# A change to a kernel

A Trainium2 kernel in raw Bass. Each change is traced through the code before it is run; then its result is given, and at the end why.

## The inputs

The reference program's inputs, by name, type and shape:

~~~text
x: float32 [4, 512, 512]
ctx_512: float32 [4, 512, 128]
L0_xattn_W0: float32 [8, 128, 64]
L0_xattn_a_self0: float32 [8, 64]
L0_xattn_a_neigh0: float32 [8, 64]
L0_xattn_b0: float32 [8, 64]
L0_xattn_W1: float32 [8, 512, 64]
L0_xattn_a_self1: float32 [8, 64]
L0_xattn_a_neigh1: float32 [8, 64]
L0_xattn_b1: float32 [8, 64]
L0_ffn_gate_w: float32 [8, 512]
L0_ffn_gate_proj: float32 [8, 352, 512]
L0_ffn_up_proj: float32 [8, 352, 512]
L0_ffn_down_proj: float32 [8, 512, 352]
L1_xattn_W_k: float32 [128, 128]
L1_xattn_b_k: float32 [128]
L1_xattn_ln_gamma: float32 [512]
L1_xattn_ln_beta: float32 [512]
L1_ffn_w_gate: float32 [512, 2048]
L1_ffn_w_up: float32 [512, 2048]
L1_ffn_w_down: float32 [2048, 512]
~~~

## The kernel

This version passes the check below. Parts that the changes do not touch are left out, as marked.

~~~python
from contextlib import ExitStack
import concourse.bass as bass
from concourse import mybir
F32 = mybir.dt.float32
F32R = mybir.dt.float32r
BF16 = mybir.dt.bfloat16
I32 = mybir.dt.int32
ALU = mybir.AluOpType
ACT = mybir.ActivationFunctionType
AX = mybir.AxisListType
P = 128
B, N, D = 4, 512, 512
T = B * N // P
TB = N // P
DC = D // P
CTX = 128
H, FO = 8, 64
E, FE = 8, 352
RE = -(-FE // P)
I = 2048
Q, RQ = I // (4 * P), 4
UNITS = Q * B
ORDER = [(b, (q - b) % Q) for b in range(B) for q in range(Q)]
# ... lines 24 to 30 stand in the diff
SLOPE = 0.2
MASK = 1e10
GAP_MIN = 65536.0
# ... lines 34 to 40 left out
def load_expert(sp, rt, dram, e, gate_up=True, down=True):
    at = slice(e, e + 1) if isinstance(e, int) else bass.ds(e, 1)
    for d in range(DC if gate_up else 0):
# ... lines 44 to 50 left out
        self.eng, self.sem, self.n = eng, sem, 0
# ... lines 52 to 59 left out
class Norm:
    def __init__(self, tag, sb, sem, X, ident, negh, banks, buffers=2, order=None, xn=None):
        self.order = order or [t % len(banks) for t in range(T)]
# ... lines 63 to 113 left out
    def dve_norm(self, eng, t):
# ... lines 115 to 118 left out
        eng.tensor_scalar(self.xn[:, t % self.nb, :], self.X[:, t, :], self.mv[:, t, 0:1], self.rstd[:, t:t + 1],
                          ALU.subtract, ALU.mult).then_inc(self.xn_ready, 1)
# ... lines 121 to 123 left out
        before = [n for n in range(t) if self.order[n] == self.order[t]]
# ... lines 125 to 129 left out
    def act_hi(self, eng, t, hi):
        eng.wait_ge(self.turned, t + 1)
        eng.copy(hi, self.bank(t).rearrange("p (d n) -> p d n", d=DC)).then_inc(self.hi_done, 1)
    def dve_lo(self, eng, t, hi, lo):
        eng.wait_ge(self.hi_done, t + 1)
        eng.tensor_tensor(lo, self.bank(t).rearrange("p (d n) -> p d n", d=DC), hi.bitcast(F32),
                          ALU.subtract).then_inc(self.lo_done, 1)
class Logits:
    XN, BANKS = 8, 3
    def __init__(self, sb, sem, outer, dram, x_t, turn_banks, GS, LT):
        self.dram, self.rt, self.X, self.ident, self.negh = dram, outer["route"], outer["X"], outer["ident"], outer["negh"]
# ... lines 141 to 209 left out
    def act_copy(self, act, t):
        out, bank = self.turned_tile(act, t)
        act.copy(out, bank).then_inc(self.x_copied[t // TB], 1)
# ... lines 213 to 231 left out
class Rank:
# ... lines 233 to 310 left out
    def dve_choose(self, chain, c):
# ... lines 312 to 321 left out
        dve.tensor_tensor(lg[:, s, :], lg[:, s, :], self.lmax[:, s].unsqueeze(2).broadcast_to([P, TB, E]),
                          ALU.subtract).then_inc(self.shifted, 1)
# ... lines 324 to 366 left out
        for k, at in ((0, self.low), (1, self.high)):
# ... lines 368 to 371 left out
        for at in (self.low, self.high):
            ins = dve.tensor_tensor(at[:, :, :], at[:, :, :], self.tw[:, :, :], ALU.mult)
        link(ins)
        for k, at in ((0, self.low), (1, self.high)):
# ... lines 376 to 395 left out
        link(dve.tensor_scalar(self.rt["slot"][:, :], self.pos2[:, :, :].rearrange("p t k -> p (t k)"), -1.0, None,
                               ALU.add))
        dve.tensor_scalar(self.at2[:, 0, :], self.rt["slot"][:, :], 7, None, ALU.arith_shift_right)
        link(dve.tensor_scalar(self.at2[:, 1, :], self.rt["slot"][:, :], P - 1, None, ALU.bitwise_and))
# ... lines 400 to 446 left out
def gather_rows(pool, rt, ident, g, b, got, index_ready):
    at = slice(g, g + 1) if isinstance(g, int) else bass.ds(g, 1)
    pool.tensor_copy(rt["index"][b][:, :], rt["token"][:, at]).then_inc(index_ready, 1)
# ... lines 450 to 453 left out
def route_again(nc, outer, dram):
    with ExitStack() as ctx:
        sems = []
        def sb(name, shape, dt=F32):
            return ctx.enter_context(nc.sbuf_tensor("rl_" + name, shape, dt))
        def sem(name):
            sems.append(nc.alloc_semaphore(name="rl_" + name))
            return sems[-1]
# ... lines 462 to 516 left out
def gat_rows(nc, outer, dram):
    X, ident, negh, flag = outer["X"], outer["ident"], outer["negh"], outer["flag"]
    with ExitStack() as ctx:
        def sb(name, shape, dt=F32):
            return ctx.enter_context(nc.sbuf_tensor("g_" + name, shape, dt))
        sems = []
        def sem(name):
            sems.append(nc.alloc_semaphore(name="ga_" + name))
            return sems[-1]
# ... lines 526 to 531 left out
        w_hi = sb("w_hi", [P, 1 + DC, D], F32R)
        w_lo = sb("w_lo", [P, 1 + DC, D], F32R)
# ... lines 534 to 539 left out
        first = sb("first", [P, P], F32R)
# ... lines 541 to 543 left out
        place = sb("place", [P, T], I32)
# ... lines 545 to 592 left out
        with nc.Block() as block:
# ... lines 594 to 742 left out
            def _(act):
                def ctx_hi(b):
                    act.wait_ge(ld_c[b], 16)
                    act.copy(c_hi[:, b, :], c_raw[:, b, :]).then_inc(c_hi_done, 1)
# ... lines 747 to 753 left out
                def hidden_hi(j):
# ... lines 755 to 758 left out
                    act.copy(h_hi[:, b % 2, fc, :], hbuf[:, j % 3, :]).then_inc(h_hi_done, 1)
# ... lines 760 to 777 left out
                def w1_hi(d):
                    act.copy(w_hi[:, 1 + d, :], w_raw[:, 1 + d, :]).then_inc(w_hi_done, 1)
                act.wait_ge(ld_w0, 16)
                act.copy(w_hi[:, 0, :], w_raw[:, 0, :]).then_inc(w_hi_done, 1)
                ctx_hi(0)
                act.wait_ge(first_made, 2)
                act.copy(first[:, :], first_raw[:, :]).then_inc(first_ready, 1)
# ... lines 785 to 796 left out
                act.copy(b1_hi[:, :], b1_row[:, :]).then_inc(b1_hi_done, 1)
# ... lines 798 to 829 left out
            def _(dve):
# ... lines 831 to 839 left out
                def args_of(b):
# ... lines 841 to 847 left out
                    dve.tensor_tensor(place[:, s], place[:, s], place_tile[:, s], ALU.add).then_inc(place_made, 1)
                def ctx_lo(b):
                    dve.wait_ge(c_hi_done, b + 1)
                    dve.tensor_tensor(c_lo[:, b, :], c_raw[:, b, :], c_hi[:, b, :].bitcast(F32),
                                      ALU.subtract).then_inc(c_lo_done, 1)
# ... lines 853 to 864 left out
                def hidden_lo(j):
                    b, fc = divmod(j, DC)
                    dve.wait_ge(h_hi_done, j + 1)
                    dve.tensor_tensor(h_lo[:, b % 2, fc, :], hbuf[:, j % 3, :], h_hi[:, b % 2, fc, :].bitcast(F32),
                                      ALU.subtract).then_inc(h_lo_done, 1)
# ... lines 870 to 893 left out
                def w1_lo(d):
                    dve.wait_ge(w_hi_done, d + 2)
                    dve.tensor_tensor(w_lo[:, 1 + d, :], w_raw[:, 1 + d, :], w_hi[:, 1 + d, :].bitcast(F32),
                                      ALU.subtract).then_inc(w1_lo_done, 1)
                rank.dve_const(chain)
                dve.wait_ge(w_hi_done, 1)
                dve.tensor_tensor(w_lo[:, 0, :], w_raw[:, 0, :], w_hi[:, 0, :].bitcast(F32),
                                  ALU.subtract).then_inc(w0_lo_done, 1)
# ... lines 902 to 917 left out
                dve.tensor_tensor(b1_lo[:, :], b1_row[:, :], b1_hi[:, :].bitcast(F32),
                                  ALU.subtract).then_inc(b1_lo_done, 1)
# ... lines 920 to 990 left out
        self.eng, self.sem, self.per, self.turn, self.n = eng, sem, per, turn, 0
# ... lines 992 to 997 left out
def gat_general(nc, outer, dram):
    X, ident, negh, ps = (outer[k] for k in ("X", "ident", "negh", "ps"))
    with ExitStack() as ctx:
        def sb(name, shape, dt=F32):
            return ctx.enter_context(nc.sbuf_tensor("gg_" + name, shape, dt))
        sems = []
        def sem(name):
            sems.append(nc.alloc_semaphore(name="gg_" + name))
            return sems[-1]
# ... lines 1007 to 1037 left out
        with nc.Block() as block:
# ... lines 1039 to 1060 left out
            def _(pe):
                pe.wait_ge(ld, 16 * 8)
                pe.wait_ge(head_const, 2)
                for layer in range(2):
                    q = L[layer]
                    first, chunks = (0, 1) if layer == 0 else (1, DC)
# ... lines 1067 to 1109 left out
            def _(dve):
# ... lines 1111 to 1118 left out
                for layer in range(2):
                    q = L[layer]
                    src, chunks = (cT, 1) if layer == 0 else (hT, DC)
                    with dve.Fori(0, T) as t:
# ... lines 1123 to 1132 left out
                        dve.sem_inc(q["neigh_ready"], 1)
# ... lines 1134 to 1189 left out
class Units:
    def __init__(self, tag, outer, w, x_hi, x_lo):
        ps = outer["ps"]
        self.w, self.w_hi, self.w_lo, self.x_hi, self.x_lo = [], [], [], x_hi, x_lo
# ... lines 1194 to 1197 left out
        sem = outer["sem"]
        self.store = outer["w_store"].rearrange("t p s (k n) -> t p s k n", k=3)
        self.got_gu, self.got_dn, self.got_last = (
            [sem(f"{tag}{name}{r}") for r in range(RQ)] for name in ("got_gu", "got_dn", "got_last"))
        self.gates, self.products = sem(tag + "gates"), sem(tag + "products")
# ... lines 1203 to 1208 stand in the diff
        return self.GU[(2 * (RQ * n + r) + 1) % 3]
    @staticmethod
    def down_at(n):
        return 0 if n == UNITS - 1 and FIRST[SPLIT[n]] == n else 2
    def acc(self, n, i):
        return self.ACC[(TB * n + i) % 3]
    def add_weights(self, t):
        self.w.append(t)
        self.w_hi.append(t[:, 0])
        self.w_lo.append(t[:, 1])
# ... lines 1219 to 1237 stand in the diff
                pe.wait_ge((self.silu, self.hid_made)[m % 2], m // 2 + 1)
            for d in range(DC):
                w = slice(P * d, P * d + P)
                ins = product3(pe, bank, self.w_hi[r][:, j, w], self.w_lo[r][:, j, w], x_hi[:, d, :], x_lo[:, d, :],
                               d == 0, d == DC - 1)
            ins.then_inc((self.gates, self.products)[j], 1)
# ... lines 1244 to 1253 stand in the diff
            at = slice(P * i, P * i + P)
            for r in range(RQ):
                ins = product3(pe, self.acc(n, i), self.hid_hi[:, r, at], self.hid_lo[:, r, at], self.w_hi[r][:, k, :],
                               self.w_lo[r][:, k, :], r == 0, r == RQ - 1)
            ins.then_inc(self.acc_done, 1)
# ... lines 1259 to 1264 left out
    def dve_hid(self, dve, n, r, sg, out):
        k = RQ * n + r
        dve.wait_ge(self.silu, k + 1)
        dve.wait_ge(self.products, k + 1)
        dve.tensor_tensor(out, sg[:, k % 2, :], self.up_bank(n, r), ALU.mult).then_inc(self.hid_made, 1)
def moe(nc, outer, dram):
    X, ident, ps, sem, rt = (outer[k] for k in ("X", "ident", "ps", "sem", "route"))
    FP = RE * P
    kd = outer["kv"]
    with ExitStack() as ctx:
        def sb(name, shape, dt=F32):
            return ctx.enter_context(nc.sbuf_tensor("m_" + name, shape, dt))
# ... lines 1277 to 1298 left out
        pre, pre_raw = outer["pre"], outer["pre_raw"]
# ... lines 1300 to 1302 left out
        gamma_ld, key_sum, centred, key_scaled = (sem("kv_" + n) for n in ("gamma_ld", "sum", "centred", "scaled"))
        mean = sb("kv_mean", [P, 2])
        pre_ld, pre_kept = ([sem(f"m_pre_{name}{k}") for k in range(n)] for name, n in (("ld", 4), ("kept", 2)))
        pre_hi, pre_lo = sem("m_pre_hi"), sem("m_pre_lo")
        gu_hi, dn_hi, ld_gu, ld_dn = rt["gu_hi"], rt["dn_hi"], rt["ld_gu"], rt["ld_dn"]
        def table(eng, g):
            at = slice(g, g + 1) if isinstance(g, int) else bass.ds(g, 1)
            return eng.value_load(rt["table"][0:1, at], min_val=0, max_val=2 * MORE - 1)
        def number(entry):
            return (entry & (NEXT - 1)).with_bounds(min_val=1, max_val=E)
        def other(entry):
            return bass.ds(entry & 1, 1)
# ... lines 1315 to 1324 stand in the diff
            return first_key[:, part, :] if b == 0 else keys[("hi", "lo")[part]][:, b - 1, :]
        CUT, MAKE, TURN = {29: 0, 30: 1, 31: 2, 32: 3}, {30: 0, 34: 1, 36: 2, 38: 3}, {31: 0, 35: 1, 37: 2}
        def at_key(g, table):
# ... lines 1328 to 1332 left out
        def moe_sync(sp):
            def reload(e1):
                sp.wait_ge(gu_lo, e1 + 1)
                load_expert(sp, rt, dram, e1 + 1, down=False)
                sp.wait_ge(dn_lo, e1 + 1)
                load_expert(sp, rt, dram, e1 + 1, gate_up=False)
            def body(g, j, i):
                k = j % 2
                sp.wait_ge(y_done, g + 2)
                sp.dma_start(rt["y_dram"][(g - 1) * P:g * P, :], y[:, k, :]).then_inc(stored[k], 16)
# ... lines 1343 to 1368 stand in the diff
            sp.dma_start(rt["y_dram"][(REAL - 1) * P:REAL * P, :], y[:, 0, :]).then_inc(stored[0], 16)
        def moe_gpsimd(pool):
            def split_down(e1, at):
# ... lines 1372 to 1384 stand in the diff
                    gather_rows(pool, rt, ident, g + 3, j % 4, got[j % 4], rt["index_ready"])
# ... lines 1386 to 1397 stand in the diff
            last = pool.value_load(rt["last_block"][0:1, 0:1], min_val=FILLED - 1, max_val=REAL - 1)
            for k, count in ((0, 16 * (last >> 1) + 32), (1, 16 * ((last + 1) >> 1) + 16)):
                pool.wait_ge(stored[k], count)
                pool.tensor_tensor(rt["hold"][:, k:k + 1], ident[:, 0:1], ident[:, 0:1], ALU.mult)
            for k in range(2):
                for t in range(TB):
                    j = 2 * t + k
                    pool.indirect_dma_start(out=early["pair"][j], out_offset=None, in_=rt["y_dram"],
                                            in_offset=bass.IndirectOffsetOnAxis(ap=rt["slot"][:, j:j + 1], axis=0)
                                            ).then_inc(early["fetched"][j], 16)
            for n, (t, k) in enumerate(((0, 0), (1, 0), (0, 1), (1, 1), (2, 0), (3, 0))):
# ... lines 1409 to 1416 left out
        def moe_tensor(pe):
            def turn_rows(b, loads):
                pe.wait_ge(got[b], 16 * loads)
# ... lines 1420 to 1446 left out
            def down(g, k, entry):
# ... lines 1448 to 1490 left out
        def moe_scalar(act):
# ... lines 1492 to 1494 left out
            def hidden_hi(g, k):
                act.wait_ge(h_turned, g + 1)
                act.copy(hT_hi[:, k, :, :], HB.rearrange("p (r n) -> p r n", r=RE)).then_inc(h_hi_done, 1)
            def rows_hi(g, k):
                act.wait_ge(x_turned, g + 1)
                act.copy(xT_hi[:, k, :, :], XB.rearrange("p (d n) -> p d n", d=DC)).then_inc(x_hi_done, 1)
            def result(g, k, stores):
                act.wait_ge(down_done, g + 1)
                act.wait_ge(stored[k], 16 * stores)
                act.copy(y[:, k, :], ACC[k]).then_inc(y_done, 1)
            def split(e1, at, ds):
                act.wait_ge(ld_gu, 16 * DC * e1 + 16 * DC)
                for d in ds:
                    act.copy(rt["gu_w_hi"][:, at, d], rt["raw_gu"][:, d].unsqueeze(1)).then_inc(gu_hi, 1)
            def body(g, j, i):
# ... lines 1510 to 1522 left out
                if not is_last(g):
                    rows_hi(g + 1, 1 - k)
# ... lines 1525 to 1536 stand in the diff
                if b >= 1:
                    for k in range(2):
                        act.wait_ge(pre_kept[k], 16 * (CHUNKS // 2))
                    act.wait_ge(kvT_made, b + 1)
                else:
                    act.wait_ge(key_scaled, 1)
                act.copy(key(b, 0)[:, 0:N], kvT(b)).then_inc(kvT_hi_done, 1)
# ... lines 1544 to 1554 stand in the diff
            act.wait_ge(ld_dn, 16 * RE)
            act.copy(rt["dn_w_hi"][:, 0], rt["raw_dn"]).then_inc(dn_hi, 1)
            act_silu(0, 0)
# ... lines 1558 to 1563 left out
        def moe_vector(dve):
            def rows_lo(g, k):
                dve.wait_ge(x_hi_done, g + 1)
                dve.tensor_tensor(xT_lo[:, k, :, :], XB.rearrange("p (d n) -> p d n", d=DC),
                                  xT_hi[:, k, :, :].bitcast(F32), ALU.subtract).then_inc(x_lo_done, 1)
# ... lines 1569 to 1572 left out
            def hidden_lo(g, k):
                dve.wait_ge(h_hi_done, g + 1)
                dve.tensor_tensor(hT_lo[:, k, :, :], HB.rearrange("p (r n) -> p r n", r=RE),
                                  hT_hi[:, k, :, :].bitcast(F32), ALU.subtract).then_inc(h_lo_done, 1)
# ... lines 1577 to 1582 left out
            def make_kvT(b):
                dve.wait_ge(kvT_done, b + 1)
                dve.tensor_scalar(kvT(b), XB, kd["bk"][:, 0:1], None, ALU.add).then_inc(kvT_made, 1)
            def centre_key():
# ... lines 1587 to 1591 left out
                dve.tensor_scalar(kvT(0), kvT(0), mean[:, 1:2], None, ALU.subtract).then_inc(centred, 1)
# ... lines 1593 to 1596 left out
            def kvT_lo(b):
                dve.wait_ge(kvT_hi_done, KEY_ORDER[b])
                dve.tensor_tensor(key(b, 1)[:, 0:N], kvT(b), key(b, 0)[:, 0:N].bitcast(F32), ALU.subtract
                                  ).then_inc(kvT_lo_done, 1)
            def kv_lo(b):
                dve.wait_ge(kv_hi_done, b + 1)
                dve.tensor_tensor(key(b, 1)[:, N:2 * N], XB, key(b, 0)[:, N:2 * N].bitcast(F32), ALU.subtract
                                  ).then_inc(kv_lo_done, 1)
# ... lines 1605 to 1611 stand in the diff
                dve.tensor_tensor(kd["c_lo"][:, s], kd["c_raw"][:, s], kd["c_hi"][:, s].bitcast(F32), ALU.subtract
                                  ).then_inc(kd_lo, 1)
            def split_down(e1, at):
                dve.wait_ge(ld_dn, 16 * RE * e1 + 16 * RE)
                dve.tensor_copy(rt["dn_w_hi"][:, at], rt["raw_dn"].unsqueeze(1)).then_inc(dn_hi, 1)
# ... lines 1617 to 1647 left out
            dve.tensor_tensor(rt["dn_w_lo"][:, 0], rt["raw_dn"], rt["dn_w_hi"][:, 0].bitcast(F32),
                              ALU.subtract).then_inc(dn_lo, 1)
# ... lines 1650 to 1657 left out
class Later:
    HALVES, HN = 6, N // 2
    def __init__(self, sb, outer):
        self.X, self.ident, self.negh, self.rt = (outer[k] for k in ("X", "ident", "negh", "route"))
        self.keys, self.u, sem = outer["keys"], outer["units"], outer["sem"]
# ... lines 1663 to 1676 left out
        self.var_ready, self.rstd_ready, self.xn_ready, self.turned, self.hi_done, self.lo_done = (
            [sem(f"l_{n}{k}") for k in range(2)] for n in ("var", "rstd", "xn", "turned", "hi", "lo"))
        self.o_done, self.o_hi_done, self.o_lo_done = sem("l_o_done"), sem("l_o_hi_done"), sem("l_o_lo_done")
        self.sim_done, self.sim_free, self.svar_ready, self.rs_ready = (
            sem("l_" + n) for n in ("sim_done", "sim_free", "svar_ready", "rs_ready"))
# ... lines 1682 to 1738 left out
    def pe_similar(self, pe, h):
        pe.wait_ge(self.o_lo_done, h + 1)
        for i in range(2):
            s = slice(P * i, P * i + P)
            product3(pe, self.AT[i], self.o_hi[:, s], self.o_lo[:, s], self.keys["hi"][:, h // 2, 0:N],
                     self.keys["lo"][:, h // 2, 0:N], True, True).then_inc(self.sim_done, 1)
# ... lines 1745 to 1750 left out
    def act_hi(self, act, k, h):
        hi = self.halves(h)[k][0]
        for i in range(2):
            act.wait_ge(self.turned[k], 2 * h + i + 1)
            act.copy(hi[:, :, P * i:P * i + P], self.four(self.AT[i])).then_inc(self.hi_done[k], 1)
    def act_o_hi(self, act, h):
        act.wait_ge(self.o_done, h + 1)
        act.copy(self.o_hi[:, :], self.AT[0][:, 0:self.HN]).then_inc(self.o_hi_done, 1)
# ... lines 1759 to 1786 left out
    def dve_lo(self, dve, k, h):
        hi, lo = self.halves(h)[k]
# ... lines 1789 to 1797 left out
    def dve_centre(self, dve, h):
        for i in range(2):
            m = 2 * h + i
            dve.wait_ge(self.sim_done, m + 1)
# ... lines 1802 to 1825 left out
class First:
    HN = N // 2
    def __init__(self, sb, outer, hid, o_parts):
        self.X, self.ident, self.negh, self.rt = (outer[k] for k in ("X", "ident", "negh", "route"))
        self.keys, self.u, self.later, self.early, sem, ps = (outer["keys"], outer["units"], outer["later"],
                                                              outer["early"], outer["sem"], outer["ps"])
# ... lines 1832 to 1834 left out
        self.first = [outer["first_key"][:, part, :] for part in range(2)]
# ... lines 1836 to 1845 left out
        self.var_ready, self.rstd_ready, self.xn_ready, self.turned, self.hi_done, self.lo_done = (
            [sem(f"a_{n}{k}") for k in range(2)] for n in ("var", "rstd", "xn", "turned", "hi", "lo"))
        self.xn_dve, self.tile_added = sem("a_xn_dve"), sem("a_tile_added")
        self.gram_done, self.gram_hi_done, self.gram_lo_done = (sem("a_gram_" + n) for n in ("done", "hi", "lo"))
# ... lines 1850 to 1852 left out
        self.sim_done, self.sim_free, self.svar_ready, self.rs_ready, self.y_ready, self.prob_ready, self.x_added = (
            sem("a_" + n) for n in ("sim_done", "sim_free", "svar", "rs", "y_ready", "prob_ready", "x_added"))
# ... lines 1855 to 1888 left out
    def pe(self, pe):
# ... lines 1890 to 1901 left out
        def context(p):
            hi, lo = self.first
# ... lines 1904 to 1910 left out
        def gram():
            hi, lo = self.first
# ... lines 1913 to 1922 left out
        def similar(t):
            hi, lo = self.first
# ... lines 1925 to 1927 left out
            product3(pe, self.SIM[t % 3], self.o_hi[:, s], self.o_lo[:, s], hi[:, 0:N], lo[:, 0:N], True, True
                     ).then_inc(self.sim_done, 1)
# ... lines 1930 to 1962 left out
        pe.wait_ge(u.got_gu[0], 16)
# ... lines 1964 to 1967 left out
        pe.wait_ge(u.got_gu[1], 16)
# ... lines 1969 to 1971 left out
        gate_up_half(0, 1, 1).then_inc(u.products, 1)
        gate_up_half(1, 0, 1).then_inc(u.gates, 1)
    def act(self, act):
# ... lines 1975 to 1979 left out
        def hi(k, t):
            to = (self.x_hi, u.x_hi[0])[k]
            act.wait_ge(self.turned[k], t + 1)
            act.copy(to[:, :, P * t:P * t + P], self.four(self.TURN[k][t])).then_inc(self.hi_done[k], 1)
        def o_hi(p):
            cols = slice(self.HN * p, self.HN * p + self.HN)
            act.wait_ge(self.o_done, p + 1)
            act.copy(self.o_hi[:, cols], self.OB[p]).then_inc(self.o_hi_done, 1)
            act.wait_ge(self.o_lo_done, p + 1)
            act.copy(self.o[:, cols], self.OB[p]).then_inc(self.o_copied, 1)
# ... lines 1990 to 1994 left out
        act.copy(self.gram[0][:, :], self.GRAM).then_inc(self.gram_hi_done, 1)
# ... lines 1996 to 2005 left out
    def dve(self, dve, chain):
# ... lines 2007 to 2055 left out
        def scores(t):
            dve.wait_ge(self.rs_ready, t // 2 + 1)
            dve.wait_ge(self.sim_done, t + 1)
# ... lines 2059 to 2067 left out
        def norm(k, t):
            out, done = ((self.xn, self.xn_dve), (self.fxn, self.xn_ready[1]))[k]
            dve.wait_ge(self.rstd_ready[k], (3, t // 2 + 1)[k])
            dve.tensor_scalar(out[:, t, :], self.X[:, t, :], self.mv[:, k, t, 0:1], self.rstd[:, k, t:t + 1],
                              ALU.subtract, ALU.mult).then_inc(done, 1)
# ... lines 2073 to 2116 left out
        for name, slot in steps.items():
            plan.setdefault((name, slot), []).append(h)
    return plan
def ffn(nc, outer, dram, out):
    X, ps, sem, rt = (outer[k] for k in ("X", "ps", "sem", "route"))
    HN = N // 2
    with ExitStack() as ctx:
        def sb(name, shape, dt=F32):
            return ctx.enter_context(nc.sbuf_tensor("f_" + name, shape, dt))
# ... lines 2126 to 2135 left out
        first = First(sb, outer, hid, o_parts)
        mag = outer["kv"]["c_raw"][:, 0:2 * N].rearrange("p (r n) -> p r n", r=RQ)
        spare = outer["raw"][:, 6 * D:6 * D + 5 * HN].bitcast(BF16).rearrange("p (k n) -> p k n", k=10)
# ... lines 2139 to 2141 left out
        LAST = UNITS - 1
        plan = later_plan()
        def due(name, slot):
            return plan.get((name, slot), ())
        def starts(n):
            return n < UNITS and FIRST[SPLIT[n]] == n
        def new(n):
            return (SPLIT[n],) if starts(n) else ()
# ... lines 2150 to 2155 stand in the diff
                    sp.wait_ge(u.acc_free, TB * Q * (c + 1))
                    sp.dma_start(out[c], X[:, TB * c:TB * c + TB, :]).then_inc(stored, 16)
            for i in range(TB):
# ... lines 2159 to 2162 left out
        def ffn_gpsimd(pool):
            def slot_work(slot):
                for h in due("centre", slot):
                    later.pool_rs(pool, h)
                for h in due("add1", slot):
                    later.pool_rstd(pool, 0, h)
                for h in due("prob", slot):
                    later.pool_rstd(pool, 1, h)
                for h in due("fetch0", slot):
                    later.fetch(pool, h, 0)
                for h in due("add0", slot):
                    later.fetch(pool, h, 1)
            first.pool(pool)
            for r in range(1, RQ):
                u.fetch_gate_up(pool, 1, r - 1)
                slot_work(r)
# ... lines 2179 to 2191 stand in the diff
                for r in range(RQ):
                    u.fetch_down(pool, s, r)
        def ffn_tensor(pe):
            def slot_work(slot):
                for h in due("turn0", slot):
                    later.pe_turn(pe, 0, h)
                for h in due("context", slot):
                    later.pe_context(pe, h)
                for h in due("similar", slot):
                    later.pe_similar(pe, h)
                for h in due("turn1", slot):
                    later.pe_turn(pe, 1, h)
            first.pe(pe)
# ... lines 2205 to 2207 left out
            for n in range(1, UNITS):
                for r in range(RQ):
                    slot_work(6 * n + r)
                    if r == 0 and n % Q == 0:
                        pe.wait_ge(later.lo_done[1], TB * (n // Q))
# ... lines 2213 to 2221 left out
        def ffn_scalar(act):
# ... lines 2223 to 2229 left out
            def late(slot):
                for h in due("norm0", slot):
                    later.act_norm(act, 0, h)
                for h in due("exp", slot):
                    later.act_exp(act, h)
                for h in due("norm1", slot):
# ... lines 2236 to 2241 left out
            def round_hid(n):
                act.wait_ge(masked, 2 * n + 2)
                if n >= 1:
# ... lines 2245 to 2250 stand in the diff
                u.act_silu(act, 0, r - 1, sg)
                late(r)
            u.act_silu(act, 0, RQ - 1, sg)
# ... lines 2254 to 2256 left out
            for n in range(1, UNITS):
                for r in range(RQ):
                    if 6 * n + r != 6:
                        early(6 * n + r)
                    u.act_silu(act, n, r, sg)
# ... lines 2262 to 2270 stand in the diff
                act.wait_ge(masked, 2 * LAST + k + 1)
                act.wait_ge(u.acc_done, TB * (LAST - 1) + 2 * k + 2)
                act.copy(hid_hi[:, :, half], hid[:, :, half]).then_inc(u.hid_hi_done, 1)
        def ffn_vector(dve):
# ... lines 2275 to 2277 left out
            def pre(slot):
                for h in due("turn0", slot):
                    later.dve_lo(dve, 0, h)
                for h in due("context", slot):
                    later.dve_o_lo(dve, h)
                for h in due("turn1", slot):
# ... lines 2284 to 2324 left out
            def split(n, r):
                dve.wait_ge(u.hid_hi_done, RQ * n + r + 1)
                dve.tensor_tensor(hid_lo[:, r, :], hid[:, r, :], hid_hi[:, r, :].bitcast(F32),
                                  ALU.subtract).then_inc(u.hid_lo_done, 1)
            def split_half(n, k):
                half = slice(HN * k, HN * k + HN)
                dve.wait_ge(u.hid_hi_done, RQ * n + k + 1)
                dve.tensor_tensor(hid_lo[:, :, half], hid[:, :, half], hid_hi[:, :, half].bitcast(F32),
                                  ALU.subtract).then_inc(u.hid_lo_done, 1)
            def evac(n, *tiles):
                for i in tiles:
# ... lines 2336 to 2341 stand in the diff
                pre(r)
                hidden(0, r)
                post(r)
            pre(6)
            keep_two(0, 0)
            keep_two(0, 1)
            for n in range(1, UNITS):
                if n >= 2:
                    pre(6 * n)
# ... lines 2351 to 2353 left out
                    split(n - 1, r)
                post(6 * n)
                for r in range(1, RQ):
# ... lines 2357 to 2362 stand in the diff
                pre(6 * n + 5)
                evac(n - 1, 1, 2)
                if n == LAST:
                    split_half(n, 0)
                keep_two(n, 1)
# ... lines 2368 to 2373 stand in the diff
    with ExitStack() as ctx:
        def sem(name):
            return ctx.enter_context(nc.semaphore(name))
        def sb(name, shape, dt=F32):
            return ctx.enter_context(nc.sbuf_tensor(name, shape, dt))
# ... lines 2379 to 2384 stand in the diff
            "flag": sb("flag", [1, 1], I32),
            "ps": ctx.enter_context(nc.psum_tensor("ps", [P, 8, 512], F32)),
# ... lines 2387 to 2389 left out
        raw = sb("raw", [P, (2 * DC * FE) + RE * D])
        gu, dn = 2 * DC * FE, RE * D
        outer["raw"] = raw
        outer["w_store"] = nc.dram_tensor("w_scratch", (Q * RQ, P, 2, 3 * D), F32, kind="Internal").ap()
        route_ = outer["route"] = {
            "raw_gu": raw[:, 0:gu].rearrange("p (d k f) -> p d k f", d=DC, k=2),
            "raw_dn": raw[:, gu:gu + dn].rearrange("p (r n) -> p r n", r=RE),
            "slot": sb("slot", [P, 2 * T], I32),
# ... lines 2398 to 2408 left out
            "xn_dram": nc.dram_tensor("xn_scratch", (B * N, D), F32, kind="Internal").ap(),
            "y_dram": nc.dram_tensor("y_scratch", (REAL * P, D), F32, kind="Internal").ap(),
# ... lines 2411 to 2413 left out
        outer["gat_arg"] = [nc.dram_tensor(f"gat_arg{b}", (N, 1), I32, kind="Internal").ap() for b in range(B)]
# ... lines 2415 to 2419 left out
        with ExitStack() as kv_inputs, ExitStack() as experts:
            kv = outer["kv"] = {"loaded": sem("kv_loaded"), "hi": sem("kv_hi")}
            for name, shape, dt in (("c_raw", [P, B * N], F32), ("c_hi", [P, B * N], F32R), ("c_lo", [P, B * N], F32R),
                                    ("wk_hi", [P, CTX], F32R), ("wk_lo", [P, CTX], F32R),
                                    ("bk", [P, 1], F32)):
                kv[name] = kv_inputs.enter_context(nc.sbuf_tensor("kv_" + name, shape, dt))
            with ExitStack() as split_only:
# ... lines 2427 to 2433 stand in the diff
            }
            outer["first_key"] = kv_inputs.enter_context(nc.sbuf_tensor("k_first", [P, 2, 2 * N], F32R))
# ... lines 2436 to 2438 left out
            for i, name in enumerate(("nmean", "ve", "rstd")):
                early[name] = small[:, (16 + 2 * i) * TB:(18 + 2 * i) * TB].rearrange("p (k t) -> p k t", k=2)
            early["pair"] = [raw[:, N * j:N * j + N] for j in range(2 * TB)]
            early["fetched"] = [sem(f"a_fetched{j}") for j in range(2 * TB)]
            early["scaled"], early["added"], early["kv_lo_done"] = sem("a_scaled"), sem("a_added"), sem("kv_lo_done")
            for name, shape in (("gu_w", [P, 2, DC, 2, FE]), ("dn_w", [P, 2, RE, D])):
                for part in ("_hi", "_lo"):
                    route_[name + part] = experts.enter_context(nc.sbuf_tensor(name + part, shape, F32R))
# ... lines 2447 to 2470 left out
def kernel(x, ctx_512, L0_xattn_W0, L0_xattn_a_self0, L0_xattn_a_neigh0, L0_xattn_b0, L0_xattn_W1,
# ... lines 2472 to 2506 left out
    in_map, dram = {}, {}
    for name, v in arrays.items():
        in_map["in_" + name] = np.ascontiguousarray(v)
        dram[name] = nc.dram_tensor("in_" + name, v.shape, mybir.dt.from_np(v.dtype), kind="ExternalInput").ap()
# ... lines 2511 to 2514 left out
~~~

## The check

Each version is built for the chip and then run in the instruction-level simulator with its race detector on. The run must end, and the outputs must be finite and agree with the reference within bounds. A version can fail by a data race, a semaphore race, a deadlock, NaN or inf, wrong values, a read of memory that it has not written, or a refusal by the build. The simulator fills memory that was never written with NaN and refuses most reads of bytes that still belong to an earlier tile.

## Change 1, to the kernel above

~~~diff
--- before.py
+++ after.py
@@ -24,7 +24,8 @@
 SPLIT = [sum(ORDER[k][1] != ORDER[k - 1][1] for k in range(1, n + 1)) for n in range(UNITS)]
 FIRST = [SPLIT.index(s) for s in range(SPLIT[-1] + 1)]
 QUARTER = [ORDER[n][1] for n in FIRST]
-CHUNKS, CW = 2 * Q * RQ, 3 * D // 2
+CHUNKS, CW = 2 * RQ * (Q - 1), 3 * D // 2
+FRESH = (Q - 1,)
 EPS = 1e-5
 EPS_ATT = 1e-6
 SCALE = float(D) ** -0.5
@@ -1203,6 +1204,86 @@
         self.silu, self.hid_made = sem(tag + "silu"), sem(tag + "hid_made")
         self.hid_hi_done, self.hid_lo_done = sem(tag + "hid_hi_done"), sem(tag + "hid_lo_done")
         self.acc_done, self.acc_free = sem(tag + "acc_done"), sem(tag + "acc_free")
+        self.raw = outer["dram"]["ffn"]
+        self.stage = [outer["raw"][:, 4 * D:6 * D]] + [outer["fresh_raw"][:, k, :] for k in range(2)]
+        self.raw_got = [sem(f"{tag}raw_got{k}") for k in range(3)]
+        self.raw_hi, self.raw_lo = sem(tag + "raw_hi"), sem(tag + "raw_lo")
+        self.kept_gu, self.kept_dn = ([sem(f"{tag}kept_{name}{r}") for r in range(RQ)] for name in ("gu", "dn"))
+        self.place = {}
+        for n in range(UNITS):
+            for slot in range(1, RQ + 1):
+                for piece in self.pieces(n, slot):
+                    self.place[piece] = len(self.place)
+    @staticmethod
+    def pieces(n, slot):
+        down = (("down", n - 1, slot - 1),) if n - 1 in FRESH and slot <= RQ // 2 else ()
+        gate_up = (("gate_up", n + 1, slot - 1),) if n + 1 in FRESH else ()
+        return down + gate_up
+    def piece_stage(self, piece):
+        return self.stage[self.place[piece] % 3].rearrange("p (k n) -> p k n", k=2)
+    def piece_tiles(self, piece):
+        kind, s, i = piece
+        return ((i, 0), (i, 1)) if kind == "gate_up" else ((2 * i, 2), (2 * i + 1, 2))
+    def load_piece(self, sp, piece):
+        kind, s, i = piece
+        at, t = self.place[piece], RQ * QUARTER[s]
+        if at >= 3:
+            sp.wait_ge(self.raw_lo, at - 2)
+        if kind == "gate_up":
+            sp.dma_start(self.stage[at % 3], self.raw[t + i][:, 0:2 * D]).then_inc(self.raw_got[at % 3], 16)
+        else:
+            sp.dma_start(self.piece_stage(piece), self.raw[t + 2 * i:t + 2 * i + 2, :, 2 * D:3 * D].rearrange("r p n -> p r n")
+                         ).then_inc(self.raw_got[at % 3], 16)
+    def keep_piece(self, sp, piece):
+        kind, s, i = piece
+        t = RQ * QUARTER[s]
+        sp.wait_ge(self.raw_lo, self.place[piece] + 1)
+        if kind == "gate_up":
+            sp.dma_start(self.store[t + i, :, :, 0:2, :], self.w[i][:, :, 0:2, :].bitcast(F32)).then_inc(self.kept_gu[i], 16)
+        else:
+            for r in (2 * i, 2 * i + 1):
+                sp.dma_start(self.store[t + r, :, :, 2, :], self.w[r][:, :, 2, :].bitcast(F32)).then_inc(self.kept_dn[r], 16)
+    def act_piece(self, act, piece):
+        kind, s, i = piece
+        at, stage = self.place[piece], self.piece_stage(piece)
+        act.wait_ge(self.raw_got[at % 3], 16 * (at // 3) + 16)
+        if kind == "gate_up":
+            act.wait_ge(self.products, RQ * (FIRST[s] - 1) + i + 1)
+            act.copy(self.w_hi[i][:, 0:2, :], stage).then_inc(self.raw_hi, 1)
+        else:
+            act.wait_ge(self.acc_done, TB * FIRST[s])
+            for k, r in enumerate((2 * i, 2 * i + 1)):
+                ins = act.copy(self.w_hi[r][:, 2, :], stage[:, k, :])
+            ins.then_inc(self.raw_hi, 1)
+    def dve_piece(self, dve, piece):
+        kind, s, i = piece
+        stage = self.piece_stage(piece)
+        dve.wait_ge(self.raw_hi, self.place[piece] + 1)
+        if kind == "gate_up":
+            dve.tensor_tensor(self.w_lo[i][:, 0:2, :], stage, self.w_hi[i][:, 0:2, :].bitcast(F32), ALU.subtract
+                               ).then_inc(self.raw_lo, 1)
+        else:
+            for k, r in enumerate((2 * i, 2 * i + 1)):
+                ins = dve.tensor_tensor(self.w_lo[r][:, 2, :], stage[:, k, :], self.w_hi[r][:, 2, :].bitcast(F32),
+                                         ALU.subtract)
+            ins.then_inc(self.raw_lo, 1)
+    @staticmethod
+    def loads(s):
+        return s + 1 - sum(f <= s for f in FRESH)
+    def wait_gate_up(self, pe, n, r):
+        s = SPLIT[n]
+        if s in FRESH:
+            pe.wait_ge(self.raw_lo, self.place["gate_up", s, r] + 1)
+        else:
+            pe.wait_ge(self.got_gu[r], 16 * self.loads(s))
+    def wait_down(self, pe, n, r):
+        s = SPLIT[n]
+        if s in FRESH:
+            pe.wait_ge(self.raw_lo, self.place["down", s, r // 2] + 1)
+        elif self.down_at(n) == 2:
+            pe.wait_ge(self.got_dn[r], 16 * self.loads(s))
+        else:
+            pe.wait_ge(self.got_last[r], 16)
     def gate_bank(self, n, r):
         return self.GU[2 * (RQ * n + r) % 3]
     def up_bank(self, n, r):
@@ -1219,19 +1300,23 @@
     def fetch_gate_up(self, pool, s, r):
         if s >= 1:
             pool.wait_ge(self.products, RQ * (FIRST[s] - 1) + r + 1)
+            if s > FRESH[0]:
+                pool.wait_ge(self.kept_gu[r], 16)
         pool.dma_start(self.w[r][:, :, 0:2, :], self.store[RQ * QUARTER[s] + r, :, :, 0:2, :]).then_inc(self.got_gu[r], 16)
     def fetch_down(self, pool, s, r):
         k = self.down_at(FIRST[s])
         got = self.got_dn if k == 2 else self.got_last
         if k == 2 and s >= 1:
             pool.wait_ge(self.acc_done, TB * FIRST[s])
+            if s > FRESH[0]:
+                pool.wait_ge(self.kept_dn[r], 16)
         elif k == 0:
             pool.wait_ge(self.products, RQ * FIRST[s] + r + 1)
         pool.dma_start(self.w[r][:, :, k, :], self.store[RQ * QUARTER[s] + r, :, :, 2, :]).then_inc(got[r], 16)
     def pe_gate_up(self, pe, n, r, up_only=False):
         c = ORDER[n][0] % 2
         x_hi, x_lo = self.x_hi[c], self.x_lo[c]
-        pe.wait_ge(self.got_gu[r], 16 * (SPLIT[n] + 1))
+        self.wait_gate_up(pe, n, r)
         for j, bank in ((0, self.gate_bank(n, r)), (1, self.up_bank(n, r)))[1 if up_only else 0:]:
             m = 2 * (RQ * n + r) + j - 3
             if m >= 0:
@@ -1244,10 +1329,7 @@
     def pe_down(self, pe, n, tiles):
         k = self.down_at(n)
         for r in range(RQ):
-            if k == 2:
-                pe.wait_ge(self.got_dn[r], 16 * (SPLIT[n] + 1))
-            else:
-                pe.wait_ge(self.got_last[r], 16)
+            self.wait_down(pe, n, r)
         for i in tiles:
             if TB * n + i >= 3:
                 pe.wait_ge(self.acc_free, TB * n + i - 2)
@@ -1315,10 +1397,12 @@
         def pipeline(eng, body):
             for g in range(1, REAL):
                 body(g, (g - 1) % 4, (g - 1) // 4)
-        def chunk(store, i, j):
-            return store[2 * i + j // 2][:, CW * (j % 2):CW * (j % 2) + CW]
-        def chunk_pair(store, i, j):
-            return store[2 * i + j // 2][:, :, CW * (j % 2):CW * (j % 2) + CW]
+        def chunk(m):
+            return dram["ffn"][m // 2][:, CW * (m % 2):CW * (m % 2) + CW]
+        def chunk_pair(m):
+            return outer["w_store"][m // 2][:, :, CW * (m % 2):CW * (m % 2) + CW]
+        SPLITS = {1 + 4 * m // 3: m for m in range(CHUNKS)}
+        LOADS = {g - 3: m for g, m in SPLITS.items() if g > 3}
         def kvT(b):
             return kd["c_raw"][:, N * b:N * b + N]
         def key(b, part):
@@ -1343,26 +1427,26 @@
                 entry = table(sp, g)
                 with sp.If((entry & MORE) != 0):
                     reload((entry & (NEXT - 1)).with_bounds(min_val=1, max_val=E - 2))
-                if g + 2 < CHUNKS:
-                    load_chunk(g, j, i)
+                if g in LOADS:
+                    load_chunk(LOADS[g])
                 if g == GAMMA:
-                    sp.wait_ge(pre_lo, CHUNKS + 1)
+                    sp.wait_ge(pre_lo, CHUNKS)
                     sp.dma_start(outer["gamma_early"], dram["gamma"].broadcast_to([P, N])).then_inc(gamma_ld, 16)
-            def load_chunk(g, j, i):
-                c = (j + 3) % 4
-                sp.wait_ge(pre_lo, g)
-                sp.dma_start(pre_raw[:, c, :], chunk(dram["ffn"], i + (j + 3) // 4, c)).then_inc(pre_ld[c], 16)
+            def load_chunk(m):
+                if m >= 4:
+                    sp.wait_ge(pre_lo, m - 3)
+                sp.dma_start(pre_raw[:, m % 4, :], chunk(m)).then_inc(pre_ld[m % 4], 16)
             sp.wait_ge(gu_lo, 1)
             load_expert(sp, rt, dram, 1, down=False)
             sp.wait_ge(dn_lo, 1)
             load_expert(sp, rt, dram, 1, gate_up=False)
-            sp.dma_start(kd["wk_raw"][:, :], dram["wkT"]).then_inc(kd["loaded"], 16)
+            sp.dma_start(kd["wk_raw"], dram["wkT"]).then_inc(kd["loaded"], 16)
             sp.dma_start(kd["bk"][:, :], dram["bk"]).then_inc(kd["loaded"], 16)
             sp.dma_start(kd["c_raw"][:, :], dram["ctxT"]).then_inc(kd["loaded"], 16)
             for k in range(2):
                 sp.sem_inc(stored[k], 16)
-            for c in range(3):
-                sp.dma_start(pre_raw[:, c, :], chunk(dram["ffn"], 0, c)).then_inc(pre_ld[c], 16)
+            for m in range(3):
+                load_chunk(m)
             reload(1)
             pipeline(sp, body)
             sp.wait_ge(y_done, REAL + 2)
@@ -1372,13 +1456,13 @@
                 pool.wait_ge(dn_hi, e1 + 1)
                 pool.tensor_tensor(rt["dn_w_lo"][:, at], rt["raw_dn"], rt["dn_w_hi"][:, at].bitcast(F32),
                                    ALU.subtract).then_inc(dn_lo, 1)
-            def split_chunk(g, j, i):
-                k = j % 2
-                pool.wait_ge(pre_hi, g)
-                pool.tensor_tensor(pre[:, k, 1, :], pre_raw[:, j, :], pre[:, k, 0, :].bitcast(F32), ALU.subtract
+            def split_chunk(m):
+                k = m % 2
+                pool.wait_ge(pre_hi, m + 1)
+                pool.tensor_tensor(pre[:, k, 1, :], pre_raw[:, m % 4, :], pre[:, k, 0, :].bitcast(F32), ALU.subtract
                                    ).then_inc(pre_lo, 1)
-                pool.wait_ge(pre_lo, g + 1)
-                pool.dma_start(chunk_pair(outer["w_store"], i, j), pre[:, k, :, :].bitcast(F32)).then_inc(pre_kept[k], 16)
+                pool.wait_ge(pre_lo, m + 1)
+                pool.dma_start(chunk_pair(m), pre[:, k, :, :].bitcast(F32)).then_inc(pre_kept[k], 16)
             def body(g, j, i):
                 if g + 3 < REAL:
                     pool.wait_ge(x_turned, g)
@@ -1386,12 +1470,11 @@
                 entry = table(pool, g)
                 with pool.If((entry & NEXT) != 0):
                     split_down(number(entry), other(entry))
-                if g <= CHUNKS:
-                    split_chunk(g, j, i)
+                if g in SPLITS:
+                    split_chunk(SPLITS[g])
             for g in range(1, 4):
                 gather_rows(pool, rt, ident, g, g, got[g], rt["index_ready"])
             split_down(1, slice(1, 2))
-            pool.sem_inc(pre_lo, 1)
             pipeline(pool, body)
             pool.wait_ge(gu_lo, E)
             pool.wait_ge(dn_lo, E)
@@ -1525,12 +1608,12 @@
                 with act.If((entry & NEXT) != 0):
                     split(number(entry), other(entry), (2, 3))
                 result(g - 1, 1 - k, 2 * i + j // 2 + 1)
-                if g <= CHUNKS:
-                    chunk_hi(j, i)
+                if g in SPLITS:
+                    chunk_hi(SPLITS[g])
                 for b in at_key(g, CUT):
                     if b == 0:
                         act.wait_ge(kd["loaded"], 48)
-                        act.copy(kd["wk_hi"][:, :], kd["wk_raw"][:, :]).then_inc(kd["hi"], 1)
+                        act.copy(kd["wk_hi"][:, :], kd["wk_raw"]).then_inc(kd["hi"], 1)
                     s = slice(N * b, N * b + N)
                     act.copy(kd["c_hi"][:, s], kd["c_raw"][:, s]).then_inc(kd["hi"], 1)
             def kvT_hi(b):
@@ -1544,11 +1627,11 @@
             def kv_hi(b):
                 act.wait_ge(kv_turned, b + 1)
                 act.copy(key(b, 0)[:, N:2 * N], XB).then_inc(kv_hi_done, 1)
-            def chunk_hi(j, i):
-                act.wait_ge(pre_ld[j], 16 * i + 16)
-                if 4 * i + j >= 2:
-                    act.wait_ge(pre_kept[j % 2], 32 * i + 16 * (j // 2))
-                act.copy(pre[:, j % 2, 0, :], pre_raw[:, j, :]).then_inc(pre_hi, 1)
+            def chunk_hi(m):
+                act.wait_ge(pre_ld[m % 4], 16 * (m // 4) + 16)
+                if m >= 2:
+                    act.wait_ge(pre_kept[m % 2], 16 * (m // 2))
+                act.copy(pre[:, m % 2, 0, :], pre_raw[:, m % 4, :]).then_inc(pre_hi, 1)
             act.sem_inc(y_done, 2)
             split(0, slice(0, 1), range(DC))
             rows_hi(0, 0)
@@ -1605,7 +1688,7 @@
             def cut(b):
                 if b == 0:
                     dve.wait_ge(kd["hi"], 1)
-                    dve.tensor_tensor(kd["wk_lo"][:, :], kd["wk_raw"][:, :], kd["wk_hi"][:, :].bitcast(F32), ALU.subtract
+                    dve.tensor_tensor(kd["wk_lo"][:, :], kd["wk_raw"], kd["wk_hi"][:, :].bitcast(F32), ALU.subtract
                                       ).then_inc(kd_lo, 1)
                 s = slice(N * b, N * b + N)
                 dve.wait_ge(kd["hi"], b + 2)
@@ -2150,6 +2233,14 @@
         def ffn_sync(sp):
             for name in ("gamma", "beta"):
                 sp.dma_start(outer["keys"][name][:, :], dram[name].broadcast_to([P, N])).then_inc(first.ld_row, 16)
+            order = list(u.place)
+            sp.wait_ge(first.sim_done, TB)
+            for piece in order[:2]:
+                u.load_piece(sp, piece)
+            for k, piece in enumerate(order):
+                if k + 2 < len(order):
+                    u.load_piece(sp, order[k + 2])
+                u.keep_piece(sp, piece)
             for n in range(UNITS):
                 if n % Q == 1 and n > Q:
                     c = n // Q - 1
@@ -2179,13 +2270,14 @@
             u.fetch_gate_up(pool, 1, RQ - 1)
             for n in range(1, UNITS):
                 for s in new(n - 1):
-                    if s >= 1:
+                    if s >= 1 and s not in FRESH:
                         for r in range(RQ):
                             u.fetch_down(pool, s, r)
                 slot_work(6 * n)
                 for r in range(RQ):
                     for s in new(n + 1):
-                        u.fetch_gate_up(pool, s, r)
+                        if s not in FRESH:
+                            u.fetch_gate_up(pool, s, r)
                     if r < RQ - 1:
                         slot_work(6 * n + r + 1)
             for s in new(LAST):
@@ -2245,6 +2337,9 @@
                     act.wait_ge(u.acc_done, TB * n)
                 for r in range(RQ):
                     act.copy(hid_hi[:, r, :], hid[:, r, :]).then_inc(u.hid_hi_done, 1)
+            def split_pieces(n, slot):
+                for piece in u.pieces(n, slot):
+                    u.act_piece(act, piece)
             first.act(act)
             for r in range(1, RQ):
                 early(r)
@@ -2262,9 +2357,12 @@
                     if r == 0:
                         round_hid(n - 1)
                     late(6 * n + r)
+                    if r >= 1:
+                        split_pieces(n, r)
                 early(6 * n + 4)
                 size(n, 0)
                 size(n, 1)
+                split_pieces(n, RQ)
                 early(6 * n + 5)
             for k in range(2):
                 half = slice(HN * k, HN * k + HN)
@@ -2336,6 +2434,9 @@
                     t = TB * ORDER[n][0] + i
                     dve.wait_ge(u.acc_done, TB * n + i + 1)
                     dve.tensor_tensor(X[:, t, :], u.acc(n, i), X[:, t, :], ALU.add).then_inc(u.acc_free, 1)
+            def split_pieces(n, slot):
+                for piece in u.pieces(n, slot):
+                    u.dve_piece(dve, piece)
             first.dve(dve, chain)
             hidden(0, 0)
             for r in range(1, RQ):
@@ -2357,6 +2458,7 @@
                     pre(6 * n + r)
                     hidden(n, r)
                     post(6 * n + r)
+                    split_pieces(n, r)
                 evac(n - 1, 0)
                 pre(6 * n + 4)
                 keep_two(n, 0)
@@ -2368,6 +2470,7 @@
                 if n == LAST:
                     split_half(n, 1)
                 evac(n - 1, 3)
+                split_pieces(n, RQ)
             evac(LAST, 0, 1, 2, 3)
         return ffn_sync, ffn_gpsimd, ffn_tensor, ffn_scalar, ffn_vector
 def build(nc, dram, out):
@@ -2379,6 +2482,7 @@
         outer = {
             "sem": sem,
             "nc": nc,
+            "dram": dram,
             "X": sb("x", [P, T, D]),
             "ident": sb("ident", [P, P]),
             "negh": sb("minus_half", [P, TB]),
@@ -2427,7 +2531,8 @@
                 outer["pre"] = split_only.enter_context(nc.sbuf_tensor("pre", [P, 2, 2, CW], F32R))
                 outer["pre_raw"] = split_only.enter_context(nc.sbuf_tensor("pre_raw", [P, 4, CW], F32))
                 outer["gamma_early"] = outer["pre_raw"][:, 3, 0:N]
-                kv["wk_raw"] = split_only.enter_context(nc.sbuf_tensor("kv_wk_raw", [P, CTX], F32))
+                outer["fresh_raw"] = split_only.enter_context(nc.sbuf_tensor("fresh_raw", [P, 2, 2 * D], F32))
+                kv["wk_raw"] = outer["fresh_raw"][:, 0, 0:CTX]
             outer["keys"] = {
                 **{name: kv_inputs.enter_context(nc.sbuf_tensor("k_" + name, [P, B - 1, 2 * N], F32R))
                    for name in ("hi", "lo")},
~~~

### Trace

1. The hunks in order.
 - Constants: `CHUNKS` 32 → 24, `FRESH = (3,)`.
 - `Units`: stages in `outer["raw"][:, 4 * D:6 * D]` and `fresh_raw`, 13 semaphores (`raw_got` 3, `raw_hi`, `raw_lo`, `kept_gu` 4, `kept_dn` 4), `place`, and the piece methods.
 - Fetches: `kept_*` waits added. PE waits go through `wait_gate_up` and `wait_down`.
 - `moe`: `SPLITS`/`LOADS` re-time the chunks, the seed `sem_inc(pre_lo, 1)` is removed, and `wk_raw` becomes a view.
 - `ffn`: SP loads and keeps pieces, Pool skips split 3, ACT and DVE split pieces.
 - `build`: `"dram"` entry; `fresh_raw` replaces `kv_wk_raw`.

2. Unit tables. `ORDER` gives quarters 0,1,2,3 | 3,0,1,2 | 2,3,0,1 | 1,2,3,0. `SPLIT` = 0,1,2,3,3,4,5,6,6,7,8,9,9,10,11,12,12 cut to 16 entries needs care: units 0–15 have 0,1,2,3,3,4,5,6,6,7,8,9,9,10,11,12. `FIRST` = 0,1,2,3,5,6,7,9,10,11,13,14,15. Split 3 starts at unit 3 with quarter 3, so `n + 1 in FRESH`, which mixes units and splits, agrees here.

3. Pieces. Unit 2, slots 1–4, gives `("gate_up", 3, 0..3)` at places 0–3. Unit 4, slots 1 and 2, gives `("down", 3, 0..1)` at places 4 and 5. Every key that the PE helpers look up exists: r 0–3 for gate_up, r // 2 in 0–1 for down.

4. Does the `moe` chunk schedule cover the 24 chunks? `1 + 4 * m // 3` gives g = 1,2,3,5,6,7,9,…,31 for m = 0..23, with no duplicates. m = 0,1,2 load up front; m = 3 loads at g = 2, m = 4 at 3, m = 23 at 28. `load_chunk(4)` waits `pre_lo` ≥ 1, chunk 0 finished; m = 23 waits 20, chunk 19, the earlier tenant of slot 3. With the seed gone, Pool's own wait `m + 1` is exactly the count after its subtract. `act.wait_ge(pre_kept[m % 2], 16 * (m // 2))` for m = 2 is 16, the store of chunk 0. Each `pre_kept` ends at 12 × 16 = 192, matching `16 * (CHUNKS // 2)`. The addresses `m // 2`, `m % 2` equal the old `2 * i + j // 2`, `j % 2`. Quarters 0–2 fill rows 0–11.

5. Does SP block itself at `GAMMA`? It now waits `pre_lo` ≥ 24, reached at Pool's g = 31 rather than the old g = 32, and SP's last load is at g = 28. The value of `GAMMA` is in lines left out. If it is a number at or past 28, as the old count of 33 would ask for, nothing hangs; a definition in terms of `CHUNKS` could only be judged from that line.

6. Where does `fresh_raw` lie? `split_only` holds `pre` 12288 B, `pre_raw` 12288 B, then `fresh_raw` 8192 B, 32768 in all. After that stack closes, `keys` hi and lo take 24576 B and `first_key` 8192 B, also 32768. The peak does not grow, and `wk_raw` keeps offset 24576. Under stack-like placement `fresh_raw` lies exactly over `first_key`. So the stage loads must follow the last read of `first_key`.

7. Is that read ordered? `sp.wait_ge(first.sim_done, TB)` demands all four `similar(t)` products, which read `first_key`. By the Trainium skill's TensorE page, matmuls complete in program order, so earlier `context` products are finished too; `o_hi` comes from them. `gram`'s call position is not printed, but the scores need its variance and it is defined before `similar`. The writers of `first_key` precede the PE reads. `wk_raw` was read long before, since the key itself is derived from `wk_lo`.

8. Stage 0 is columns 2048–3071 of `raw`, which are `early["pair"][4]` and `[5]`, the two rows sets of tile 2. `similar(2)` needs the normalised, context-attended tile 2, which needs the sums of those pairs, so `sim_done` 4 covers them. `spare` begins at 6·D = 3072, just beyond. Where `Later` places its fetched rows is left out.

9. SP order. Loads 0 and 1; then load 2, keep 0 (`raw_lo` 1), load 3 (`raw_lo` 1), keep 1, load 4 (`raw_lo` 2), keep 2, load 5 (`raw_lo` 3), keep 3 (`raw_lo` 4), keep 4, keep 5. Each load precedes any wait on a later piece. Stage reuse: load 3 waits piece 0's DVE subtract, which itself follows ACT's read. `raw_got[0]` for piece 3 waits 32, and load 3 was issued after the first 16 was observed, so no two transfers share the count.

10. May ACT overwrite `w` at unit 2? Piece i waits `products` ≥ 4·2 + i + 1, i.e. unit 2, round i complete; only unit 2 uses split 2. At slot 1 ACT has already passed `act_silu(2, 1)`, whose gate follows that product on the PE. At slot 4 it needs products 12, whose bank wait is on an earlier silu. DVE's `w_lo` write waits `raw_hi`, hence the same product. Down pieces wait `acc_done` ≥ 12, the same count `round_hid(3)` has just met in unit 4, so this adds no cycle. Two copies precede one increment; the PSUM page states ScalarE and VectorE queues are strict FIFO, so the last completion covers both.

11. Can the new ACT↔DVE coupling hang? ACT slot r: silu, `late`, piece; DVE slot r: `hidden`, `post`, piece. DVE waits for ACT work that precedes the next silu. A hang would need ACT work up to its piece, such as `late(6n + r)`, to wait on DVE work behind DVE's piece, such as `pre(6n + r + 1)`, `hidden(n, r + 1)` or `post(6n + r + 1)`; the plan is left out, and no printed line shows that. In slot 4 ACT's piece precedes `early(6n + 5)`, while DVE's comes last, which leaves ACT free. PE's down of unit 3 needs `raw_lo` 5 and 6, supplied after `hidden(4, 1)` and `hidden(4, 2)`; DVE evacuates tile 0 only after round 3, consistent with down after the gate/up rounds, though the PE lines are left out.

12. Counts after the skip. `loads(4)` = 5 − 1 = 4: fetches 0,1,2,4. `loads(7)` = 7: fetches 0,1,2,4,5,6,7. Pool skips only split 3 at n = 2 (gate_up) and n = 4 (down). `fetch_gate_up(4)` waits `kept_gu[r]` 16, so the outgoing store has finished reading `w`; split 7 later reads those DRAM rows behind the same wait. `fetch_down(4)` waits `acc_done` 20 and `kept_dn[r]`. Split 12 uses slot 0 and `got_last`; its WAR guard is `products`.

13. Operands. `stage` viewed `[P, 2, 512]` matches `w_hi[i][:, 0:2, :]`; the down source `r p n -> p r n` is DRAM-side and its SBUF view keeps partitions in dim 0. SP moves F32 to F32, with `.bitcast(F32)` on the kept weights, so no HWDGE cast arises. Low parts subtract the rounded high part as elsewhere. The total of semaphores cannot be formed; 13 is small growth.

14. Weighing: the riskiest access is the stage load over `first_key` and the pair columns, closed by `sp.wait_ge(first.sim_done, TB)`. Residual risk sits in the unseen `GAMMA`, `Later` buffers and plan. No printed line yields a fault, so a pass is forecast.

Verdict before the run: it passes the check (chance of passing: 75 in 100).

### Result

The version passed the check. It also gave the right result on a Trainium2 chip.

## Why change 1 passed

A near version deadlocked:

~~~text
DeadlockException: Deadlock detected!
simulate(): machine quiescent with 7 timeline(s) still parked — deadlock:
  Core 0: ACT waits for SP, SP waits for ACT.
  The program has branches, so an instruction said to be still to come may never run.
  Core 0: ACT is stuck at I-17236 (EventSemaphore, just before kernel.py:1634): m_pre_ld2 (Sem153) is 0 and must be >= 16. SP I-3874 (DMACopy, kernel.py:1438) would add 16, but comes 70 instructions after I-3698, where SP is stuck; 4 more instructions would add to it.
[cut]
~~~

From that version to this one:

~~~diff
--- before.py
+++ after.py
@@ -1446,5 +1446,5 @@
             for k in range(2):
                 sp.sem_inc(stored[k], 16)
-            for m in range(2):
+            for m in range(3):
                 load_chunk(m)
             reload(1)
~~~

The fragile place is the hand-over between the opening loads and the table `LOADS = {g - 3: m for g, m in SPLITS.items() if g > 3}`. `SPLITS` places chunks 0, 1, 2 at g = 1, 2, 3, so the filter drops exactly those three; the first table entry is chunk 3 at g = 2. `for m in range(3): load_chunk(m)` supplies the dropped ones, so all 24 chunks are loaded once.

With `range(2)`, chunk 2 is loaded by nothing. ACT at g = 3 runs `chunk_hi(2)`, whose `act.wait_ge(pre_ld[m % 4], 16 * (m // 4) + 16)` asks `pre_ld[2]` for 16. The message shows that: `m_pre_ld2 (Sem153) is 0 and must be >= 16`. The remaining loads on that semaphore are chunks 6, 10, 14, 18 and 22, five in all, matching I-3874 and "4 more instructions".

SP cannot reach chunk 6, due at g = 6. The wait that holds I-3698 is not shown; likely it is `sp.wait_ge(y_done, g + 2)` at g = 4, which needs 6. ACT, stopped after `result(2, ...)`, has given 2 + 3 = 5.

The deciding rule comes from the code: every chunk that ACT waits for needs its own load, issued from a point SP reaches without that chunk.

The trace in hindsight. Step 4 decided it: it matched "m = 0,1,2 load up front" with "m = 3 loads at g = 2", the very seam that the near version breaks.

Step 5 is false in "at or past 28 … nothing hangs". At 28, SP would wait for `pre_lo` 24, which needs ACT's g = 31; there `result` first waits for a `stored` count of 16 × 16 = 256, the seed plus 15 stores, and the fifteenth is issued by SP no earlier than g = 29. So 28 would hang (not run).

Steps 5, 7 and 11 leaned on left-out lines: `GAMMA`, the place of `gram`, and the plan. The pass settles that none of these stops or spoils the simulated run, and the chip result was right too.

To carry over. When a change splits a stream of loads into an opening loop and a filtered table, check that the two together cover every index exactly once, and that the issuing engine reaches each load without needing the chunk it brings.
